# A change to a kernel

A Trainium2 kernel in raw Bass. Each change is traced through the code before it is run; then its result is given, and at the end why.

## The inputs

The reference program's inputs, by name, type and shape:

~~~text
L0_attn_hidden_states: float32 [2, 2048, 256]
L0_attn_Wq: float32 [256, 256]
L0_attn_bq: float32 [256]
L0_attn_Wk: float32 [256, 256]
L0_attn_bk: float32 [256]
L0_attn_Wv: float32 [256, 256]
L0_attn_bv: float32 [256]
L0_ffn_W_r: float32 [256, 256]
L0_ffn_W_k: float32 [256, 256]
L0_ffn_W_v: float32 [256, 256]
L0_ffn_mu_r: float32 [256]
L0_ffn_mu_k: float32 [256]
~~~

## The kernel

This version passes the check below. Parts that the changes do not touch are left out, as marked.

~~~python
from contextlib import ExitStack
import numpy as np
import concourse.bass as bass
from concourse import mybir
F32 = mybir.dt.float32
BF16 = mybir.dt.bfloat16
ALU = mybir.AluOpType
ACT = mybir.ActivationFunctionType
AX = mybir.AxisListType
BATCH, SEQ, DIM = 2, 2048, 256
HEADS, HEAD_DIM = 16, 16
PAIRS = HEAD_DIM // 2
P = 128
CHUNKS = DIM // P
TOK = 512
HALF = SEQ // 2
BLOCKS = SEQ // TOK
TILES = SEQ // P
TPB = TOK // P
ALL_HEADS = BATCH * HEADS
LAST = ALL_HEADS - 1
A_GROUPS = BATCH * BLOCKS
PARTS = 3
BANDS = [(a, c) for a in range(PARTS) for c in range(PARTS - a)]
LOADS = 2 * len(BANDS)
ROWS = len(BANDS) * HEAD_DIM
ROWS_M = ROWS + PARTS
VCOLS = 32
SCALE = float(HEAD_DIM) ** -0.5
EPS = 1e-5
DMA = 16
QUAD = 4
QUADS = ALL_HEADS // QUAD
QUAD_ROWS = QUAD * HEAD_DIM
QUAD_STEPS = 6
STACKS = 4
STAGES = 8
UNITS = TILES * BLOCKS
SCORE_BANKS = 3
PV_CREDIT = 2
RING_CREDIT = 2
MAX_UNITS = 2 * TILES
LEAD = 3
EARLY = 2 * LEAD
NEG_CYCLE = TILES - LEAD + 1
CTX_CYCLE = 2
CTX_BUFS = 4
TURN_CYCLES = (5, 7, 14)
R_CYCLE = 10
POOL_OUT = A_GROUPS - 2
EARLY_BLOCKS = len(TURN_CYCLES)
def projections():
    for b in range(BATCH):
        first = b * QUADS // BATCH
        yield from (("qk", first, n) for n in range(BLOCKS))
        yield from (("v", b, n) for n in range(TILES // 2))
        for g in range(first + 1, first + QUADS // BATCH):
            yield from (("qk", g, n) for n in range(BLOCKS))
WORK = list(projections())
BEFORE_MAXIMA = BLOCKS + TILES // 2
STORED = {(g, n): s for s, (g, n) in enumerate((g, n) for kind, g, n in WORK if kind == "qk" and g > 0)}
def period_ops(h):
    for kt in range(TILES):
        ops = []
        if kt == CTX_CYCLE and h > 0:
            ops.append(("ctx", h - 1, 0))
        if kt == NEG_CYCLE and h < LAST:
            ops.append(("neg", h + 1, 0))
        for u in (2 * kt + EARLY, 2 * kt + EARLY + 1):
            if u < MAX_UNITS:
                if h + 1 <= LAST:
                    ops.append(("max", h + 1, u))
                    if u == MAX_UNITS - 1:
                        ops.append(("cut", h + 1, 0))
            elif h + 2 <= LAST:
                ops.append(("max", h + 2, u - MAX_UNITS))
        yield ops
OPENING = [("max", 0, u) for u in range(MAX_UNITS)] + [("cut", 0, 0)]
OPENING += [("max", 1, 0), ("max", 1, 1), ("neg", 0, 0)] + [("max", 1, u) for u in range(2, EARLY)]
def ring_len(ops):
    return sum(kind != "cut" for kind, _, _ in ops)
RING_BASE = [ring_len(OPENING)]
NEG_READ = [ring_len(OPENING[:OPENING.index(("neg", 0, 0)) + 1])]
CTX_READ = []
for _h in range(ALL_HEADS):
    _ops = [op for ops in period_ops(_h) for op in ops]
    if _h > 0:
        CTX_READ.append(RING_BASE[_h] + ring_len(_ops[:_ops.index(("ctx", _h - 1, 0)) + 1]))
    if _h < LAST:
        NEG_READ.append(RING_BASE[_h] + ring_len(_ops[:_ops.index(("neg", _h + 1, 0)) + 1]))
    RING_BASE.append(RING_BASE[_h] + ring_len(_ops))
RING_TOTAL = RING_BASE[ALL_HEADS] + 1
CTX_READ.append(RING_TOTAL)
def stacked(h):
    return DMA * LOADS * (h // STACKS + 1 + (h % STACKS == 0))
def build(nc, x_tok, x_ch, w_qk, b_qk, w_v, b_v, w_rkv, mu, cos_t, sin_t, ident, ident_h, out):
    raw_d = nc.dram_tensor("qk_raw", (QUADS, P, SEQ), F32, kind="Internal").ap()
    with ExitStack() as ctx:
        def sb(name, shape, dt=F32):
            return ctx.enter_context(nc.sbuf_tensor(name, shape, dt))
        def pb(name, shape):
            return ctx.enter_context(nc.psum_tensor(name, shape, F32))
        def sem(name):
            return ctx.enter_context(nc.semaphore(name))
        v_all = sb("v_all", [P, ALL_HEADS, TILES, HEAD_DIM])
        xz = sb("xz", [P, BATCH * TILES * DIM])
        q_stack = sb("q_stack", [P, STACKS, SEQ], BF16)
        k_stack = sb("k_stack", [P, STACKS, SEQ], BF16)
        probs = sb("probs", [P, 2, BLOCKS, TOK])
        rope = sb("rope", [P, 7 * SEQ])
        ctx_ring = sb("ctx_ring", [P, CTX_BUFS, TILES, HEAD_DIM])
        ctx_turn = sb("ctx_turn", [P, TOK])
        id32 = sb("id32", [P, P])
        id16 = sb("id16", [P, P], BF16)
        w_qk_s = sb("w_qk_s", [P, CHUNKS, QUADS // BATCH * P])
        w_v_s = sb("w_v_s", [P, CHUNKS, DIM])
# ... lines 117 to 122 left out
        tile_max = sb("tile_max", [P, 2, TILES, 2])
        neg_max = sb("neg_max", [P, TILES])
        neg_rest = sb("neg_rest", [P, TILES])
        neg_cuts = sb("neg_cuts", [P, PARTS, TILES], BF16)
        neg_rows = sb("neg_rows", [P, P], BF16)
        zeros = sb("zeros", [P, TILES])
        eps_s = sb("eps_s", [P, TILES])
        minus_half = sb("minus_half", [P, TILES])
        recip = sb("recip", [P, TPB, BLOCKS])
        stats = sb("stats", [P, BATCH * TILES, 6])
        moments = sb("moments", [P, BATCH * TILES, 2])
        rstd = sb("rstd", [P, BATCH * TILES])
# ... lines 135 to 143 left out
        taken = [0]
        def cut(words):
            a = rope[:, taken[0]:taken[0] + words]
            taken[0] += words
            return a
# ... lines 149 to 157 left out
        relu = free[:, 6 * TPB * DIM:7 * TPB * DIM].rearrange("p (c t) -> p c t", c=CHUNKS)
        score_ps = [pb(f"score_ps{i}", [P, TOK]) for i in range(SCORE_BANKS)]
        ring_ps = [pb(f"ring_ps{i}", [P, 2 * TOK]) for i in range(2)]
        pv_ps = pb("pv_ps", [P, TOK])
        proj_ps = (*score_ps, pv_ps)
        turn_ps = ring_ps[RING_BASE[LAST] % 2]
        r_ps = ring_ps[(RING_BASE[LAST] + 1) % 2]
        value_ps = score_ps[0:2]
        key_ps = (score_ps[2], pv_ps)
        x_in = [sem(f"x_in{i}") for i in range(A_GROUPS)]
        w_first_in = sem("w_first_in")
# ... lines 169 to 187 left out
        ones_set = sem("ones_set")
        neg_in = [sem(f"neg_in{i}") for i in range(STACKS)]
        scores_ready = sem("scores_ready")
        exps_done = sem("exps_done")
        pv_done = sem("pv_done")
        pv_copied = sem("pv_copied")
        v_aug_ready = sem("v_aug_ready")
        ring_filled = sem("ring_filled")
        ring_freed = sem("ring_freed")
        neg_ready = sem("neg_ready")
        neg_step = sem("neg_step")
        neg_cut = sem("neg_cut")
        recip_ready = sem("recip_ready")
        x_tok_in = sem("x_tok_in")
        z_ready = sem("z_ready")
        c_in = sem("c_in")
        c_small = sem("c_small")
# ... lines 205 to 211 left out
        y_ch_ready = sem("y_ch_ready")
# ... lines 213 to 226 left out
        block = ctx.enter_context(nc.Block())
        def after(eng, signal, count):
            if count > 0:
                eng.wait_ge(signal, count)
        def half_of(i):
            return slice(i * HALF, (i + 1) * HALF)
        def z_tile(tile):
            return z_all[:, tile % TILES, tile // TILES, :]
        def z_block(n):
            t = n % BLOCKS * TPB
            return z_all[:, t:t + TPB, n // BLOCKS, :]
        @block.sync
        def _(sp):
            def load_x(n):
                b, t = n // BLOCKS, n % BLOCKS * TOK
                sp.dma_start(x_s[:, b, :, t:t + TOK], x_ch[:, :, n * TOK:(n + 1) * TOK].rearrange("c p t -> p c t"))\
                    .then_inc(x_in[n], DMA)
            def swap(n):
                sp.wait_ge(evacuated, n + 1)
                t = slice(n * TOK, (n + 1) * TOK)
                for e in range(2):
                    sp.dma_start(swapped[e::2, t], raw[1 - e::2, t]).then_inc(swap_in[n // 2], DMA)
            def load_part(h, part, t):
                buf, side, row = h % STACKS, h // QUAD % 2, h % QUAD * HEAD_DIM
# ... lines 251 to 260 left out
            def load_stacks(h):
                for part in range(PARTS):
                    yield from load_part(h, part, slice(0, SEQ))
            def store_raw(n):
                _, g, t = WORK[n]
                s = STORED[g, t]
                sp.wait_ge(evacuated, n + 1)
                sp.dma_start(raw_d[g, :, t * TOK:(t + 1) * TOK], stage[:, s % STAGES, :])\
                    .then_inc(stage_out[s % STAGES], DMA)
            def load_raw(g):
                for n in range(BLOCKS):
                    s = STORED[g, n]
                    sp.wait_ge(stage_out[s % STAGES], (s // STAGES + 1) * DMA)
                if g == 1:
                    sp.wait_ge(low_ready, 2)
                else:
                    sp.wait_ge(quad_ready, g - 1)
                sp.dma_start(raw, raw_d[g, :, :]).then_inc(raw_in, DMA)
                for e in range(2):
                    sp.dma_start(swapped[e::2, :], raw_d[g, 1 - e::2, :]).then_inc(raw_in, DMA)
            def load_neg(h):
                sp.wait_ge(ring_freed, RING_CREDIT + NEG_READ[h])
                for a in range(PARTS):
                    sp.dma_start(q_stack[ROWS + a:ROWS + a + 1, h % STACKS, :],
                                 neg_rows[a * TILES:(a + 1) * TILES, :]).then_inc(neg_in[h % STACKS], DMA)
            for n in range(BLOCKS):
                load_x(n)
            swap(0)
# ... lines 289 to 295 left out
            for i in range(2):
                for part, signal in enumerate((high_ready, mid_ready, low_ready)):
                    sp.wait_ge(signal, i + 1)
                    for _ in load_part(0, part, half_of(i)):
                        pass
# ... lines 301 to 308 left out
            load_neg(0)
            sp.wait_ge(evacuated, len(WORK))
            for b in range(BATCH):
                sp.dma_start(z_all[:, :, b, :], x_tok[b * SEQ:(b + 1) * SEQ, :].rearrange("(t p) d -> p t d", p=P))\
                    .then_inc(x_tok_in, DMA)
            sp.dma_start(w_rkv_s[:, :, :, :], w_rkv.rearrange("w (c p) n -> p w c n", p=P)).then_inc(c_in, DMA)
            sp.dma_start(mu_s[:, :, :], mu).then_inc(c_in, DMA)
            for h in range(LAST):
                load_neg(h + 1)
                if h % QUAD == 0 and 2 + h // QUAD < QUADS:
                    load_raw(2 + h // QUAD)
                if h + STACKS < ALL_HEADS:
                    sp.wait_ge(scores_ready, (h + 1) * UNITS)
                    sp.wait_ge(quad_ready, (h + STACKS) // QUAD)
                    for _ in load_stacks(h + STACKS):
                        pass
            out_t = out.rearrange("(t p) d -> p t d", p=P)
            for g in range(A_GROUPS):
                if g < POOL_OUT:
                    sp.wait_ge(out_ready, g + 1)
                else:
                    sp.wait_ge(last_ready, g + 1 - POOL_OUT)
                sp.dma_start(out_t[:, g * TPB:(g + 1) * TPB, :], z_block(g))\
                    .then_inc(out_done, DMA)
            sp.wait_ge(out_done, DMA * A_GROUPS)
        @block.tensor
        def _(pe):
            pe.sem_inc(pv_done, PV_CREDIT)
            def project(n):
# ... lines 338 to 351 left out
                else:
# ... lines 353 to 355 left out
                    for k in range(2):
                        t = (2 * i + k) * P
                        for c in range(CHUNKS):
                            mm = pe.matmul(bank[:, k * DIM:(k + 1) * DIM], x_s[:, a, c, t:t + P], w_v_s[:, c, :],
                                           start=c == 0, stop=c == CHUNKS - 1, skip_group_check=True)
                mm.then_inc(projected, 1)
            def maximum(k, h, unit):
                pe.wait_ge(ring_freed, k + 1)
                buf, qt, lo = h % STACKS, unit // 2, unit % 2 * 2 * TOK
                if unit == 0:
                    pe.wait_ge(stack_in[buf], stacked(h))
                for c in range(2):
                    for g in range(0, P, VCOLS):
                        mm = pe.matmul(ring_ps[k % 2][g:g + VCOLS, c * TOK:(c + 1) * TOK],
                                       q_stack[0:ROWS, buf, qt * P + g:qt * P + g + VCOLS],
                                       k_stack[0:ROWS, buf, lo + c * TOK:lo + (c + 1) * TOK], start=True, stop=True)
                    if c:
                        mm.then_inc(ring_filled, 1)
                    yield
            def negatives(k, h):
                pe.wait_ge(neg_cut, h + 1)
                pe.wait_ge(ring_freed, k + 1)
                rows = neg_cuts[:, :, :].rearrange("p a t -> p (a t)")
                for g in range(0, PARTS * TILES, VCOLS):
                    top = min(g + VCOLS, PARTS * TILES)
                    mm = pe.matmul(ring_ps[k % 2][g:top, 0:P], rows[:, g:top], id16[:, :], start=True, stop=True)
                mm.then_inc(ring_filled, 1)
                yield
            def context(k, h):
                pe.wait_ge(pv_copied, h + 1)
                pe.wait_ge(ring_freed, k + 1)
                slot = turn_ps if h == LAST else ring_ps[k % 2]
                for c in range(TPB):
                    mm = pe.transpose(slot[:, c * P:(c + 1) * P], ctx_turn[:, c * P:(c + 1) * P], id32[:, :])
                mm.then_inc(ring_filled, 1)
                yield
            def ring_ops(ops, k):
                for kind, h, unit in ops:
                    if kind == "cut":
                        continue
                    if kind == "max":
                        yield from maximum(k, h, unit)
                    elif kind == "neg":
                        yield from negatives(k, h)
                    else:
                        yield from context(k, h)
                    k += 1
            def pv(h, kt):
                for j in range(BLOCKS):
                    pe.wait_ge(exps_done, SCORE_BANKS + h * UNITS + kt * BLOCKS + j + 1)
                    mm = pe.matmul(pv_ps[j * VCOLS:(j + 1) * VCOLS, :], v_aug[:, h % 2, kt, :],
                                   probs[:, kt % 2, j, :], start=kt == 0, stop=kt == TILES - 1,
                                   skip_group_check=True)
                mm.then_inc(pv_done, 1)
            def turn(n):
                pe.wait_ge(y_ready, n + 1)
                after(pe, y_ch_ready, n)
                for c in range(CHUNKS):
                    for q in range(TPB):
                        mm = pe.transpose(turn_ps[:, c * TOK + q * P:c * TOK + (q + 1) * P],
                                          y_blk[:, n % 4, q, c * P:(c + 1) * P], id32[:, :])
                        if (c, q) == (CHUNKS - 1, TPB - 1):
                            mm.then_inc(y_turned, 1)
                        yield
            def project_r(n):
                pe.wait_ge(mixed_ready, n + 1)
                after(pe, gate_ready, n)
                for q in range(TPB):
                    for c in range(CHUNKS):
                        mm = pe.matmul(r_ps[:, q * DIM:(q + 1) * DIM], mixed[:, n % 2, 0, c, q * P:(q + 1) * P],
                                       w_rkv_s[:, 0, c, :], start=c == 0, stop=c == CHUNKS - 1,
                                       skip_group_check=True)
                        if (q, c) == (TPB - 1, CHUNKS - 1):
                            mm.then_inc(r_ready, 1)
                        yield
            def beside(kt):
                if kt == TURN_CYCLES[0]:
                    pe.wait_ge(ring_freed, RING_CREDIT + RING_TOTAL - 1)
                    return turn(0)
                if kt in TURN_CYCLES:
                    return turn(TURN_CYCLES.index(kt))
                if kt == R_CYCLE:
                    return project_r(0)
                return None
            def period(h):
                k = RING_BASE[h]
                stage_c = iter(())
                pe.wait_ge(neg_in[h % STACKS], (h // STACKS + 1) * PARTS * DMA)
                for kt, ops in enumerate(period_ops(h)):
                    work = ring_ops(ops, k)
                    k += ring_len(ops)
                    for j in range(BLOCKS):
                        n = h * UNITS + kt * BLOCKS + j
                        pe.wait_ge(exps_done, n + 1)
                        for g in range(0, P, VCOLS):
                            mm = pe.matmul(score_ps[n % SCORE_BANKS][g:g + VCOLS, :],
                                           k_stack[0:ROWS_M, h % STACKS, kt * P + g:kt * P + g + VCOLS],
                                           q_stack[0:ROWS_M, h % STACKS, j * TOK:(j + 1) * TOK],
                                           start=True, stop=True)
                        mm.then_inc(scores_ready, 1)
                        next(work, None)
                        if h == LAST:
                            if j == 0:
                                stage_c = beside(kt) or stage_c
                            if not R_CYCLE <= kt < TURN_CYCLES[-1] or j % 2:
                                next(stage_c, None)
                    for _ in work:
                        pass
                    if kt == 0:
                        if h > 0:
                            pv(h - 1, TILES - 1)
                    else:
                        if kt == 1:
                            pe.wait_ge(v_aug_ready, h + 1)
                            after(pe, pv_copied, h)
                        pv(h, kt - 1)
                for _ in stage_c:
                    pass
            n = 0
            while n < BEFORE_MAXIMA:
# ... lines 476 to 486 left out
            for h in range(ALL_HEADS):
                if h == LAST:
                    pe.wait_ge(c_in, 2 * DMA)
                period(h)
            pv(LAST, TILES - 1)
            pe.wait_ge(y_ch_ready, EARLY_BLOCKS)
            for _ in ring_ops([("ctx", LAST, 0)], RING_TOTAL - 1):
                pass
            def value(n):
                pe.wait_ge(key_ready, n + 1)
                after(pe, gated_ready, 2 * n)
                for q in range(TPB):
                    for c in range(CHUNKS):
                        mm = pe.matmul(value_ps[q // 2][:, q % 2 * DIM:(q % 2 + 1) * DIM],
                                       key_act[:, n % 2, c, q * P:(q + 1) * P], w_rkv_s[:, 2, c, :],
                                       start=c == 0, stop=c == CHUNKS - 1, skip_group_check=True)
                    if q % 2:
                        mm.then_inc(kv_ready, 1)
            def project_key(n):
                pe.wait_ge(mixed_ready, n + 1)
                after(pe, relu_ready, n)
                for m, o in enumerate(key_ps):
                    for c in range(CHUNKS):
                        mm = pe.matmul(o[:, :], w_rkv_s[:, 1, c, m * P:(m + 1) * P], mixed[:, n % 2, 1, c, :],
                                       start=c == 0, stop=c == CHUNKS - 1)
                mm.then_inc(k_ready, 1)
            project_key(0)
            pe.wait_ge(ring_freed, RING_CREDIT + RING_TOTAL)
            for n in range(1, A_GROUPS):
                if EARLY_BLOCKS <= n + 1 < A_GROUPS:
                    for _ in turn(n + 1):
                        pass
                if n + 1 < A_GROUPS:
# ... lines 520 to 530 left out
        def _(act):
# ... lines 532 to 562 left out
            def cut_high(i):
                act.wait_ge(rot_ready, i + 1)
                act.activation(cuts[:, 0, 0, half_of(i)], raw[:, half_of(i)], ACT.Copy).then_inc(high_ready, 1)
            def cut_mid(i):
                act.wait_ge(rest_ready, i + 1)
                act.activation(cuts[:, 0, 1, half_of(i)], raw[:, half_of(i)], ACT.Copy).then_inc(mid_ready, 1)
# ... lines 569 to 578 left out
            for s in range(STAGES):
                act.wait_ge(stage_out[s], len(range(s, len(STORED), STAGES)) * DMA)
            act.sem_inc(exps_done, SCORE_BANKS)
            def period(h):
                for kt in range(TILES):
                    if kt == 1 and h > 0:
                        copy_pv(h)
                    act.wait_ge(pv_done, h * TILES + kt + 1)
                    for j in range(BLOCKS):
                        n = h * UNITS + kt * BLOCKS + j
                        act.wait_ge(scores_ready, n + 1)
                        act.activation(probs[:, kt % 2, j, :], score_ps[n % SCORE_BANKS][:, :], ACT.Exp,
                                       scale=SCALE).then_inc(exps_done, 1)
            def copy_pv(h):
                act.wait_ge(pv_done, PV_CREDIT + h * TILES)
                if h > 1:
                    act.wait_ge(recip_ready, h)
                act.copy(ctx_turn[:, :], pv_ps[:, :]).then_inc(pv_copied, 1)
            for h in range(ALL_HEADS):
                period(h)
            copy_pv(ALL_HEADS)
            def take_turned(n):
                act.wait_ge(y_turned, n + 1)
                after(act, mixed_ready, n)
                for c in range(CHUNKS):
                    ins = act.copy(y_ch[:, n % 2, c, 1:TOK + 1], turn_ps[:, c * TOK:(c + 1) * TOK])
                ins.then_inc(y_ch_ready, 1)
                act.wait_ge(edge_ready, n + 1)
                act.wait_ge(y_ch_ready, n + 1)
                for w in range(2):
                    for c in range(CHUNKS):
                        ins = act.mul(prev_part[:, w, c, :], y_ch[:, n % 2, c, 0:TOK], mu_c[:, w, c:c + 1])
                ins.then_inc(prev_ready, 1)
            def sigmoid(n):
                act.wait_ge(r_ready, n + 1)
                after(act, gated_ready, 2 * (n - 1))
                act.activation(gate[:, n % 2].rearrange("p t d -> p (t d)"), r_ps[:, :], ACT.Sigmoid)\
                    .then_inc(gate_ready, 1)
            def take_key(n):
                act.wait_ge(k_ready, n + 1)
                after(act, key_ready, n)
                for c, o in enumerate(key_ps):
                    ins = act.activation(relu[:, c, :], o[:, :], ACT.Relu)
                ins.then_inc(relu_ready, 1)
# ... lines 623 to 633 left out
        def _(pool):
            pool.memset(k_stack[ROWS:ROWS_M, :, :], 1.0).then_inc(ones_set, 1)
            pool.wait_ge(ones_set, 1)
            pool.memset(zeros[:, :], 0.0)
            pool.memset(eps_s[:, :], EPS)
            pool.memset(minus_half[:, :], -0.5)
            pool.memset(v_aug[:, :, :, HEAD_DIM + 1:VCOLS], 0.0)
            pool.memset(v_aug[:, :, :, HEAD_DIM:HEAD_DIM + 1], 1.0).then_inc(ones_set, 1)
            pool.wait_ge(ones_set, 2)
            def lay_v(h):
                if h > 1:
                    pool.wait_ge(pv_done, PV_CREDIT + (h - 1) * TILES)
                d = h % HEADS * HEAD_DIM
                pool.tensor_tensor(v_aug[:, h % 2, :, 0:HEAD_DIM], v_all[:, h],
                                   b_v_s[:, d:d + HEAD_DIM].unsqueeze(1).broadcast_to([P, TILES, HEAD_DIM]), ALU.add)\
                    .then_inc(v_aug_ready, 1)
            def cut_maxima(h):
                pool.wait_ge(neg_ready, h + 1)
                pool.tensor_tensor(neg_cuts[:, 0, :], neg_max[:, :], zeros[:, :], ALU.add).then_inc(neg_step, 1)
                pool.wait_ge(neg_step, h * 3 + 1)
                pool.tensor_tensor(neg_rest[:, :], neg_max[:, :], neg_cuts[:, 0, :], ALU.subtract).then_inc(neg_step, 1)
                pool.wait_ge(neg_step, h * 3 + 2)
                pool.tensor_tensor(neg_cuts[:, 1, :], neg_rest[:, :], zeros[:, :], ALU.add).then_inc(neg_step, 1)
                pool.wait_ge(neg_step, h * 3 + 3)
                pool.tensor_tensor(neg_cuts[:, 2, :], neg_rest[:, :], neg_cuts[:, 1, :], ALU.subtract)\
                    .then_inc(neg_cut, 1)
            def add_context(h):
                pool.wait_ge(ring_freed, RING_CREDIT + CTX_READ[h])
                z = z_heads[:, :, h, :]
                pool.tensor_tensor(z, z, ctx_ring[:, h % CTX_BUFS], ALU.add).then_inc(z_ready, 1)
            def turn_quad(g):
                pool.wait_ge(raw_in, 3 * g * DMA)
                pool.tensor_tensor(raw, raw, cos_s, ALU.mult).then_inc(quad_step, 1)
                pool.tensor_tensor(swapped, swapped, sin_s, ALU.mult).then_inc(quad_step, 1)
            def cut_quad_high(g):
                base = (g - 1) * QUAD_STEPS
                pool.wait_ge(quad_step, base + 2)
                pool.tensor_tensor(raw, raw, swapped, ALU.add).then_inc(quad_step, 1)
                if g > 1:
                    for b in range(STACKS):
                        pool.wait_ge(stack_in[b], stacked((g - 2) * QUAD + b))
                pool.wait_ge(quad_step, base + 3)
                pool.tensor_copy(cuts[:, g % 2, 0, :], raw).then_inc(quad_step, 1)
            def cut_quad_mid(g):
                base = (g - 1) * QUAD_STEPS
                pool.wait_ge(quad_step, base + 4)
                pool.tensor_tensor(raw, raw, cuts[:, g % 2, 0, :], ALU.subtract).then_inc(quad_step, 1)
                pool.wait_ge(quad_step, base + 5)
                pool.tensor_copy(cuts[:, g % 2, 1, :], raw).then_inc(quad_step, 1)
            def cut_quad_low(g):
                pool.wait_ge(quad_step, g * QUAD_STEPS)
                pool.tensor_tensor(cuts[:, g % 2, 2, :], raw, cuts[:, g % 2, 1, :], ALU.subtract).then_inc(quad_ready, 1)
# ... lines 686 to 715 left out
            def inverse(dst, lo, hi, count, signal):
                pool.wait_ge(moments_ready, count)
                pool.tensor_tensor(dst[:, lo:hi], moments[:, lo:hi, 1], eps_s[:, 0:hi - lo], ALU.add).then_inc(eps_added, 1)
                eps_count[0] += 1
                pool.wait_ge(eps_added, eps_count[0])
                pool.tensor_tensor(dst[:, lo:hi], dst[:, lo:hi], minus_half[:, 0:hi - lo], ALU.pow).then_inc(signal, 1)
# ... lines 722 to 734 left out
        def _(dve):
            def turn_half(i):
                t = half_of(i)
                dve.wait_ge(tables_in[i], 2 * DMA)
                dve.wait_ge(swap_in[i], 4 * DMA)
                dve.wait_ge(evacuated, 2 * (i + 1))
                dve.tensor_tensor(raw[:, t], raw[:, t], cos_s[:, t], ALU.mult)
                dve.tensor_tensor(swapped[:, t], swapped[:, t], sin_s[:, t], ALU.mult).then_inc(products, 1)
                dve.wait_ge(products, i + 1)
                dve.tensor_tensor(raw[:, t], raw[:, t], swapped[:, t], ALU.add).then_inc(rot_ready, 1)
            def cut_rest(i):
                t = half_of(i)
                dve.wait_ge(high_ready, i + 1)
                dve.tensor_tensor(raw[:, t], raw[:, t], cuts[:, 0, 0, t], ALU.subtract).then_inc(rest_ready, 1)
            def cut_low(i):
                t = half_of(i)
                dve.wait_ge(mid_ready, i + 1)
                dve.tensor_tensor(cuts[:, 0, 2, t], raw[:, t], cuts[:, 0, 1, t], ALU.subtract).then_inc(low_ready, 1)
            dve.sem_inc(recip_ready, 1)
            dve.sem_inc(ring_freed, RING_CREDIT)
            turn_half(0)
            cut_rest(0)
# ... lines 757 to 760 left out
            def ring_reads(ops, k):
                for kind, h, unit in ops:
                    if kind == "cut":
                        dve.wait_ge(ring_freed, RING_CREDIT + k)
                        dve.tensor_reduce(neg_max[:, :], tile_max[:, h % 2], AX.X, ALU.max, negate=True)\
                            .then_inc(neg_ready, 1)
                        continue
                    slot = turn_ps if (kind, h) == ("ctx", LAST) else ring_ps[k % 2]
                    dve.wait_ge(ring_filled, k + 1)
                    if kind == "max":
                        if unit == 0:
                            after(dve, neg_ready, h - 1)
                        dve.reduce_max(tile_max[:, h % 2, unit // 2, unit % 2:unit % 2 + 1], slot[:, :], AX.X)\
                            .then_inc(ring_freed, 1)
                    elif kind == "neg":
                        if h > 0:
                            prev = h - 1
                            dve.wait_ge(neg_in[prev % STACKS], (prev // STACKS + 1) * PARTS * DMA)
                        dve.tensor_copy(neg_rows[0:PARTS * TILES, :], slot[0:PARTS * TILES, 0:P])\
                            .then_inc(ring_freed, 1)
                    else:
                        dve.wait_ge(ring_freed, RING_CREDIT + k)
                        turned = slot[:, 0:TOK].rearrange("p (c j v) -> p c j v", c=TPB, j=BLOCKS)
                        dve.reciprocal(recip[:, :, :], turned[:, :, :, HEAD_DIM]).then_inc(recip_ready, 1)
                        dve.wait_ge(recip_ready, h + 2)
                        after(dve, z_ready, h - CTX_BUFS + 1)
                        o = ctx_ring[:, h % CTX_BUFS].rearrange("p (j c) d -> p c j d", c=TPB)
                        dve.tensor_tensor(o, turned[:, :, :, 0:HEAD_DIM],
                                          recip[:, :, :].unsqueeze(3).broadcast_to([P, TPB, BLOCKS, HEAD_DIM]), ALU.mult)\
                            .then_inc(ring_freed, 1)
                    k += 1
            stat_count = [0]
            def tile_stats(tiles):
                base = stat_count[0]
                stat_count[0] += len(tiles)
                for n, tile in enumerate([*tiles, None]):
                    if tile is not None:
                        dve.bn_stats(stats[:, tile, :], z_tile(tile)).then_inc(stat_step, 1)
                    if n:
                        dve.wait_ge(stat_step, base + n)
                        dve.bn_aggr(moments[:, tiles[n - 1], :], stats[:, tiles[n - 1], :]).then_inc(moments_ready, 1)
            def normalise(n):
                after(dve, y_turned, n - 1)
                for q in range(TPB):
                    tile = n * TPB + q
                    ins = dve.tensor_scalar(y_blk[:, n % 4, q, :], z_tile(tile), moments[:, tile, 0:1],
                                            rstd[:, tile:tile + 1], ALU.subtract, ALU.mult)
                ins.then_inc(y_ready, 1)
            def edge(n):
                if n % BLOCKS == 0:
                    after(dve, prev_ready, n - 1)
                    dve.memset(y_ch[:, n % 2, :, 0:1], 0.0).then_inc(edge_ready, 1)
                else:
                    dve.wait_ge(y_ch_ready, n)
                    dve.tensor_copy(y_ch[:, n % 2, :, 0:1], y_ch[:, (n + 1) % 2, :, TOK:TOK + 1])\
                        .then_inc(edge_ready, 1)
            def take_turned(n):
                dve.wait_ge(y_turned, n + 1)
                after(dve, mixed_ready, n - 1)
                for c in range(CHUNKS):
                    ins = dve.tensor_copy(y_ch[:, n % 2, c, 1:TOK + 1], turn_ps[:, c * TOK:(c + 1) * TOK])
                ins.then_inc(y_ch_ready, 1)
                dve.wait_ge(edge_ready, n + 1)
                dve.wait_ge(y_ch_ready, n + 1)
                after(dve, mixed_ready, n)
                for w in range(2):
                    for c in range(CHUNKS):
                        ins = dve.tensor_scalar(prev_part[:, w, c, :], y_ch[:, n % 2, c, 0:TOK], mu_c[:, w, c:c + 1],
                                                None, ALU.mult)
                ins.then_inc(prev_ready, 1)
            def mix(n):
                dve.wait_ge(prev_ready, n + 1)
                after(dve, k_ready, n - 1)
                for w in range(2):
                    for c in range(CHUNKS):
                        ins = dve.scalar_tensor_tensor(mixed[:, n % 2, w, c, :], y_ch[:, n % 2, c, 1:TOK + 1],
                                                       mu_s[:, w, c:c + 1], prev_part[:, w, c, :],
                                                       ALU.mult, ALU.add)
                ins.then_inc(mixed_ready, 1)
            def square(n):
                dve.wait_ge(relu_ready, n + 1)
                after(dve, kv_ready, 2 * (n - 1))
                dve.tensor_tensor(key_act[:, n % 2], relu, relu, ALU.mult).then_inc(key_ready, 1)
            def finish(n, half):
                t = slice(2 * half, 2 * half + 2)
                dve.wait_ge(kv_ready, 2 * n + half + 1)
                dve.wait_ge(gate_ready, n + 1)
                dve.tensor_tensor(gated[:, t].rearrange("p t d -> p (t d)"), value_ps[half][:, :],
                                  gate[:, n % 2, t].rearrange("p t d -> p (t d)"), ALU.mult).then_inc(gated_ready, 1)
                dve.wait_ge(gated_ready, 2 * n + half + 1)
                dve.tensor_tensor(z_block(n)[:, t], gated[:, t], y_blk[:, n % 4, t], ALU.add).then_inc(z2_ready, 1)
            def block_stats(n, half):
                dve.wait_ge(z2_ready, 2 * n + half + 1)
                tile_stats(range(n * TPB + 2 * half, n * TPB + 2 * half + 2))
            def period(h):
                k = RING_BASE[h]
                for ops in period_ops(h):
                    ring_reads(ops, k)
                    k += ring_len(ops)
# ... lines 860 to 862 left out
            dve.wait_ge(c_in, 2 * DMA)
            dve.tensor_scalar(mu_c[:, :, :], mu_s[:, :, :], -1.0, 1.0, ALU.mult, ALU.add).then_inc(c_small, 1)
            dve.wait_ge(z_ready, HEADS)
            tile_stats(range(TILES))
            period(LAST)
# ... lines 868 to 874 left out
                if n < 2:
                    mix(n)
                    normalise(n + 2)
            ring_reads([("ctx", LAST, 0)], RING_TOTAL - 1)
            dve.wait_ge(z_ready, ALL_HEADS)
            tile_stats(range(TILES, TILES + TILES // 2))
            square(0)
# ... lines 882 to 908 left out
def rotary_tables():
    inv = np.power(np.float32(10000.0), np.float32(-2.0) * np.arange(PAIRS, dtype=np.float32) / np.float32(HEAD_DIM))
    ang = np.arange(SEQ, dtype=np.float32)[None, :] * inv.astype(np.float32)[:, None]
    cos, sin = np.cos(ang).astype(np.float32), np.sin(ang).astype(np.float32)
    return (np.tile(np.repeat(cos, 2, axis=0), (P // HEAD_DIM, 1)),
            np.tile(np.stack([-sin, sin], axis=1).reshape(HEAD_DIM, SEQ), (P // HEAD_DIM, 1)))
def kernel(**inputs):
# ... lines 916 to 939 left out
    args = [nc.dram_tensor(n, a.shape, mybir.dt.from_np(a.dtype), kind="ExternalInput").ap()
            for n, a in arrays.items()]
    out = nc.dram_tensor("out", (BATCH * SEQ, DIM), F32, kind="ExternalOutput").ap()
# ... lines 943 to 946 left out
~~~

## The check

Each version is built for the chip and then run in the instruction-level simulator with its race detector on. The run must end, and the outputs must be finite and agree with the reference within bounds. A version can fail by a data race, a semaphore race, a deadlock, NaN or inf, wrong values, a read of memory that it has not written, or a refusal by the build. The simulator fills memory that was never written with NaN and refuses most reads of bytes that still belong to an earlier tile.

## Change 1, to the kernel above

~~~diff
--- before.py
+++ after.py
@@ -43,8 +43,7 @@
 LEAD = 3
 EARLY = 2 * LEAD
 NEG_CYCLE = TILES - LEAD + 1
-CTX_CYCLE = 2
-CTX_BUFS = 4
+CTX_BUFS = 2
 TURN_CYCLES = (5, 7, 14)
 R_CYCLE = 10
 POOL_OUT = A_GROUPS - 2
@@ -62,10 +61,6 @@
 def period_ops(h):
     for kt in range(TILES):
         ops = []
-        if kt == CTX_CYCLE and h > 0:
-            ops.append(("ctx", h - 1, 0))
-        if kt == NEG_CYCLE and h < LAST:
-            ops.append(("neg", h + 1, 0))
         for u in (2 * kt + EARLY, 2 * kt + EARLY + 1):
             if u < MAX_UNITS:
                 if h + 1 <= LAST:
@@ -74,23 +69,22 @@
                         ops.append(("cut", h + 1, 0))
             elif h + 2 <= LAST:
                 ops.append(("max", h + 2, u - MAX_UNITS))
+        if h > 0 and kt < 2:
+            ops.append((("turn", "recip")[kt], h - 1, 0))
         yield ops
 OPENING = [("max", 0, u) for u in range(MAX_UNITS)] + [("cut", 0, 0)]
 OPENING += [("max", 1, 0), ("max", 1, 1), ("neg", 0, 0)] + [("max", 1, u) for u in range(2, EARLY)]
 def ring_len(ops):
-    return sum(kind != "cut" for kind, _, _ in ops)
+    return sum(kind in ("max", "neg") for kind, _, _ in ops)
 RING_BASE = [ring_len(OPENING)]
-NEG_READ = [ring_len(OPENING[:OPENING.index(("neg", 0, 0)) + 1])]
-CTX_READ = []
+FIRST_NEG_READ = ring_len(OPENING[:OPENING.index(("neg", 0, 0)) + 1])
 for _h in range(ALL_HEADS):
-    _ops = [op for ops in period_ops(_h) for op in ops]
-    if _h > 0:
-        CTX_READ.append(RING_BASE[_h] + ring_len(_ops[:_ops.index(("ctx", _h - 1, 0)) + 1]))
-    if _h < LAST:
-        NEG_READ.append(RING_BASE[_h] + ring_len(_ops[:_ops.index(("neg", _h + 1, 0)) + 1]))
-    RING_BASE.append(RING_BASE[_h] + ring_len(_ops))
-RING_TOTAL = RING_BASE[ALL_HEADS] + 1
-CTX_READ.append(RING_TOTAL)
+    RING_BASE.append(RING_BASE[_h] + sum(ring_len(_ops) for _ops in period_ops(_h)))
+RING_TOTAL = RING_BASE[ALL_HEADS]
+def item(h, kt, j):
+    return h * UNITS + kt * BLOCKS + j + h + (kt >= NEG_CYCLE and h < LAST)
+def neg_item(h):
+    return item(h - 1, NEG_CYCLE, 0) - 1
 def stacked(h):
     return DMA * LOADS * (h // STACKS + 1 + (h % STACKS == 0))
 def build(nc, x_tok, x_ch, w_qk, b_qk, w_v, b_v, w_rkv, mu, cos_t, sin_t, ident, ident_h, out):
@@ -108,8 +102,8 @@
         k_stack = sb("k_stack", [P, STACKS, SEQ], BF16)
         probs = sb("probs", [P, 2, BLOCKS, TOK])
         rope = sb("rope", [P, 7 * SEQ])
-        ctx_ring = sb("ctx_ring", [P, CTX_BUFS, TILES, HEAD_DIM])
-        ctx_turn = sb("ctx_turn", [P, TOK])
+        ctx_turn = sb("ctx_turn", [P, CTX_BUFS, TILES, VCOLS])
+        ctx_part = sb("ctx_part", [P, TILES, HEAD_DIM])
         id32 = sb("id32", [P, P])
         id16 = sb("id16", [P, P], BF16)
         w_qk_s = sb("w_qk_s", [P, CHUNKS, QUADS // BATCH * P])
@@ -128,7 +122,7 @@
         zeros = sb("zeros", [P, TILES])
         eps_s = sb("eps_s", [P, TILES])
         minus_half = sb("minus_half", [P, TILES])
-        recip = sb("recip", [P, TPB, BLOCKS])
+        recip = sb("recip", [P, CTX_BUFS, TILES])
         stats = sb("stats", [P, BATCH * TILES, 6])
         moments = sb("moments", [P, BATCH * TILES, 2])
         rstd = sb("rstd", [P, BATCH * TILES])
@@ -160,8 +154,7 @@
         ring_ps = [pb(f"ring_ps{i}", [P, 2 * TOK]) for i in range(2)]
         pv_ps = pb("pv_ps", [P, TOK])
         proj_ps = (*score_ps, pv_ps)
-        turn_ps = ring_ps[RING_BASE[LAST] % 2]
-        r_ps = ring_ps[(RING_BASE[LAST] + 1) % 2]
+        turn_ps, r_ps = ring_ps
         value_ps = score_ps[0:2]
         key_ps = (score_ps[2], pv_ps)
         x_in = [sem(f"x_in{i}") for i in range(A_GROUPS)]
@@ -190,14 +183,16 @@
         scores_ready = sem("scores_ready")
         exps_done = sem("exps_done")
         pv_done = sem("pv_done")
-        pv_copied = sem("pv_copied")
+        pv_turned = sem("pv_turned")
         v_aug_ready = sem("v_aug_ready")
         ring_filled = sem("ring_filled")
         ring_freed = sem("ring_freed")
         neg_ready = sem("neg_ready")
         neg_step = sem("neg_step")
         neg_cut = sem("neg_cut")
+        neg_rows_ready = sem("neg_rows_ready")
         recip_ready = sem("recip_ready")
+        ctx_ready = sem("ctx_ready")
         x_tok_in = sem("x_tok_in")
         z_ready = sem("z_ready")
         c_in = sem("c_in")
@@ -279,10 +274,9 @@
                 for e in range(2):
                     sp.dma_start(swapped[e::2, :], raw_d[g, 1 - e::2, :]).then_inc(raw_in, DMA)
             def load_neg(h):
-                sp.wait_ge(ring_freed, RING_CREDIT + NEG_READ[h])
-                for a in range(PARTS):
-                    sp.dma_start(q_stack[ROWS + a:ROWS + a + 1, h % STACKS, :],
-                                 neg_rows[a * TILES:(a + 1) * TILES, :]).then_inc(neg_in[h % STACKS], DMA)
+                sp.wait_ge(neg_rows_ready, h + 1)
+                sp.dma_start(q_stack[ROWS:ROWS_M, h % STACKS, :], neg_rows[0:PARTS * TILES, :])\
+                    .then_inc(neg_in[h % STACKS], DMA)
             for n in range(BLOCKS):
                 load_x(n)
             swap(0)
@@ -318,7 +312,7 @@
                 if h % QUAD == 0 and 2 + h // QUAD < QUADS:
                     load_raw(2 + h // QUAD)
                 if h + STACKS < ALL_HEADS:
-                    sp.wait_ge(scores_ready, (h + 1) * UNITS)
+                    sp.wait_ge(scores_ready, item(h, TILES - 1, BLOCKS - 1) + 1)
                     sp.wait_ge(quad_ready, (h + STACKS) // QUAD)
                     for _ in load_stacks(h + STACKS):
                         pass
@@ -372,37 +366,26 @@
                     if c:
                         mm.then_inc(ring_filled, 1)
                     yield
-            def negatives(k, h):
+            def negatives(h, bank):
                 pe.wait_ge(neg_cut, h + 1)
-                pe.wait_ge(ring_freed, k + 1)
                 rows = neg_cuts[:, :, :].rearrange("p a t -> p (a t)")
                 for g in range(0, PARTS * TILES, VCOLS):
                     top = min(g + VCOLS, PARTS * TILES)
-                    mm = pe.matmul(ring_ps[k % 2][g:top, 0:P], rows[:, g:top], id16[:, :], start=True, stop=True)
-                mm.then_inc(ring_filled, 1)
-                yield
-            def context(k, h):
-                pe.wait_ge(pv_copied, h + 1)
-                pe.wait_ge(ring_freed, k + 1)
-                slot = turn_ps if h == LAST else ring_ps[k % 2]
-                for c in range(TPB):
-                    mm = pe.transpose(slot[:, c * P:(c + 1) * P], ctx_turn[:, c * P:(c + 1) * P], id32[:, :])
-                mm.then_inc(ring_filled, 1)
-                yield
+                    mm = pe.matmul(bank[g:top, 0:P], rows[:, g:top], id16[:, :], start=True, stop=True)
+                return mm
             def ring_ops(ops, k):
                 for kind, h, unit in ops:
-                    if kind == "cut":
-                        continue
                     if kind == "max":
                         yield from maximum(k, h, unit)
+                        k += 1
                     elif kind == "neg":
-                        yield from negatives(k, h)
-                    else:
-                        yield from context(k, h)
-                    k += 1
+                        pe.wait_ge(ring_freed, k + 1)
+                        negatives(h, ring_ps[k % 2]).then_inc(ring_filled, 1)
+                        k += 1
+                        yield
             def pv(h, kt):
                 for j in range(BLOCKS):
-                    pe.wait_ge(exps_done, SCORE_BANKS + h * UNITS + kt * BLOCKS + j + 1)
+                    pe.wait_ge(exps_done, SCORE_BANKS + item(h, kt, j) + 1)
                     mm = pe.matmul(pv_ps[j * VCOLS:(j + 1) * VCOLS, :], v_aug[:, h % 2, kt, :],
                                    probs[:, kt % 2, j, :], start=kt == 0, stop=kt == TILES - 1,
                                    skip_group_check=True)
@@ -430,7 +413,7 @@
                         yield
             def beside(kt):
                 if kt == TURN_CYCLES[0]:
-                    pe.wait_ge(ring_freed, RING_CREDIT + RING_TOTAL - 1)
+                    pe.wait_ge(ring_freed, RING_CREDIT + RING_TOTAL)
                     return turn(0)
                 if kt in TURN_CYCLES:
                     return turn(TURN_CYCLES.index(kt))
@@ -440,17 +423,22 @@
             def period(h):
                 k = RING_BASE[h]
                 stage_c = iter(())
-                pe.wait_ge(neg_in[h % STACKS], (h // STACKS + 1) * PARTS * DMA)
+                pe.wait_ge(neg_in[h % STACKS], (h // STACKS + 1) * DMA)
                 for kt, ops in enumerate(period_ops(h)):
                     work = ring_ops(ops, k)
                     k += ring_len(ops)
+                    if kt == NEG_CYCLE and h < LAST:
+                        n = neg_item(h + 1)
+                        pe.wait_ge(exps_done, n + 1)
+                        negatives(h + 1, score_ps[n % SCORE_BANKS]).then_inc(scores_ready, 1)
                     for j in range(BLOCKS):
-                        n = h * UNITS + kt * BLOCKS + j
+                        n = item(h, kt, j)
+                        queries = q_stack[0:ROWS_M, h % STACKS, :].rearrange("r (c j t) -> r j c t", j=BLOCKS, t=VCOLS)
                         pe.wait_ge(exps_done, n + 1)
                         for g in range(0, P, VCOLS):
                             mm = pe.matmul(score_ps[n % SCORE_BANKS][g:g + VCOLS, :],
                                            k_stack[0:ROWS_M, h % STACKS, kt * P + g:kt * P + g + VCOLS],
-                                           q_stack[0:ROWS_M, h % STACKS, j * TOK:(j + 1) * TOK],
+                                           queries[:, j],
                                            start=True, stop=True)
                         mm.then_inc(scores_ready, 1)
                         next(work, None)
@@ -467,7 +455,7 @@
                     else:
                         if kt == 1:
                             pe.wait_ge(v_aug_ready, h + 1)
-                            after(pe, pv_copied, h)
+                            after(pe, pv_turned, h)
                         pv(h, kt - 1)
                 for _ in stage_c:
                     pass
@@ -489,9 +477,6 @@
                     pe.wait_ge(c_in, 2 * DMA)
                 period(h)
             pv(LAST, TILES - 1)
-            pe.wait_ge(y_ch_ready, EARLY_BLOCKS)
-            for _ in ring_ops([("ctx", LAST, 0)], RING_TOTAL - 1):
-                pass
             def value(n):
                 pe.wait_ge(key_ready, n + 1)
                 after(pe, gated_ready, 2 * n)
@@ -510,8 +495,8 @@
                         mm = pe.matmul(o[:, :], w_rkv_s[:, 1, c, m * P:(m + 1) * P], mixed[:, n % 2, 1, c, :],
                                        start=c == 0, stop=c == CHUNKS - 1)
                 mm.then_inc(k_ready, 1)
+            pe.wait_ge(pv_turned, ALL_HEADS)
             project_key(0)
-            pe.wait_ge(ring_freed, RING_CREDIT + RING_TOTAL)
             for n in range(1, A_GROUPS):
                 if EARLY_BLOCKS <= n + 1 < A_GROUPS:
                     for _ in turn(n + 1):
@@ -581,22 +566,23 @@
             act.sem_inc(exps_done, SCORE_BANKS)
             def period(h):
                 for kt in range(TILES):
-                    if kt == 1 and h > 0:
-                        copy_pv(h)
+                    if kt == NEG_CYCLE and h < LAST:
+                        copy_neg(h + 1)
                     act.wait_ge(pv_done, h * TILES + kt + 1)
                     for j in range(BLOCKS):
-                        n = h * UNITS + kt * BLOCKS + j
+                        n = item(h, kt, j)
                         act.wait_ge(scores_ready, n + 1)
                         act.activation(probs[:, kt % 2, j, :], score_ps[n % SCORE_BANKS][:, :], ACT.Exp,
                                        scale=SCALE).then_inc(exps_done, 1)
-            def copy_pv(h):
-                act.wait_ge(pv_done, PV_CREDIT + h * TILES)
-                if h > 1:
-                    act.wait_ge(recip_ready, h)
-                act.copy(ctx_turn[:, :], pv_ps[:, :]).then_inc(pv_copied, 1)
+            def copy_neg(h):
+                n = neg_item(h)
+                act.wait_ge(scores_ready, n + 1)
+                act.wait_ge(neg_in[(h - 1) % STACKS], ((h - 1) // STACKS + 1) * DMA)
+                act.copy(neg_rows[0:PARTS * TILES, :], score_ps[n % SCORE_BANKS][0:PARTS * TILES, 0:P])\
+                    .then_inc(neg_rows_ready, 1)
+                act.sem_inc(exps_done, 1)
             for h in range(ALL_HEADS):
                 period(h)
-            copy_pv(ALL_HEADS)
             def take_turned(n):
                 act.wait_ge(y_turned, n + 1)
                 after(act, mixed_ready, n)
@@ -658,9 +644,13 @@
                 pool.tensor_tensor(neg_cuts[:, 2, :], neg_rest[:, :], neg_cuts[:, 1, :], ALU.subtract)\
                     .then_inc(neg_cut, 1)
             def add_context(h):
-                pool.wait_ge(ring_freed, RING_CREDIT + CTX_READ[h])
+                pool.wait_ge(recip_ready, h + 1)
+                pool.tensor_tensor(ctx_part[:, :, :], ctx_turn[:, h % CTX_BUFS, :, 0:HEAD_DIM],
+                                   recip[:, h % CTX_BUFS].unsqueeze(2).broadcast_to([P, TILES, HEAD_DIM]), ALU.mult)\
+                    .then_inc(ctx_ready, 1)
+                pool.wait_ge(ctx_ready, h + 1)
                 z = z_heads[:, :, h, :]
-                pool.tensor_tensor(z, z, ctx_ring[:, h % CTX_BUFS], ALU.add).then_inc(z_ready, 1)
+                pool.tensor_tensor(z, z, ctx_part[:, :, :], ALU.add).then_inc(z_ready, 1)
             def turn_quad(g):
                 pool.wait_ge(raw_in, 3 * g * DMA)
                 pool.tensor_tensor(raw, raw, cos_s, ALU.mult).then_inc(quad_step, 1)
@@ -750,7 +740,6 @@
                 t = half_of(i)
                 dve.wait_ge(mid_ready, i + 1)
                 dve.tensor_tensor(cuts[:, 0, 2, t], raw[:, t], cuts[:, 0, 1, t], ALU.subtract).then_inc(low_ready, 1)
-            dve.sem_inc(recip_ready, 1)
             dve.sem_inc(ring_freed, RING_CREDIT)
             turn_half(0)
             cut_rest(0)
@@ -764,31 +753,30 @@
                         dve.wait_ge(ring_freed, RING_CREDIT + k)
                         dve.tensor_reduce(neg_max[:, :], tile_max[:, h % 2], AX.X, ALU.max, negate=True)\
                             .then_inc(neg_ready, 1)
-                        continue
-                    slot = turn_ps if (kind, h) == ("ctx", LAST) else ring_ps[k % 2]
-                    dve.wait_ge(ring_filled, k + 1)
-                    if kind == "max":
-                        if unit == 0:
-                            after(dve, neg_ready, h - 1)
-                        dve.reduce_max(tile_max[:, h % 2, unit // 2, unit % 2:unit % 2 + 1], slot[:, :], AX.X)\
-                            .then_inc(ring_freed, 1)
-                    elif kind == "neg":
-                        if h > 0:
-                            prev = h - 1
-                            dve.wait_ge(neg_in[prev % STACKS], (prev // STACKS + 1) * PARTS * DMA)
-                        dve.tensor_copy(neg_rows[0:PARTS * TILES, :], slot[0:PARTS * TILES, 0:P])\
-                            .then_inc(ring_freed, 1)
+                    elif kind == "turn":
+                        turn_context(h)
+                    elif kind == "recip":
+                        invert_sums(h)
                     else:
-                        dve.wait_ge(ring_freed, RING_CREDIT + k)
-                        turned = slot[:, 0:TOK].rearrange("p (c j v) -> p c j v", c=TPB, j=BLOCKS)
-                        dve.reciprocal(recip[:, :, :], turned[:, :, :, HEAD_DIM]).then_inc(recip_ready, 1)
-                        dve.wait_ge(recip_ready, h + 2)
-                        after(dve, z_ready, h - CTX_BUFS + 1)
-                        o = ctx_ring[:, h % CTX_BUFS].rearrange("p (j c) d -> p c j d", c=TPB)
-                        dve.tensor_tensor(o, turned[:, :, :, 0:HEAD_DIM],
-                                          recip[:, :, :].unsqueeze(3).broadcast_to([P, TPB, BLOCKS, HEAD_DIM]), ALU.mult)\
-                            .then_inc(ring_freed, 1)
-                    k += 1
+                        slot = ring_ps[k % 2]
+                        dve.wait_ge(ring_filled, k + 1)
+                        k += 1
+                        if kind == "max":
+                            if unit == 0:
+                                after(dve, neg_ready, h - 1)
+                            dve.reduce_max(tile_max[:, h % 2, unit // 2, unit % 2:unit % 2 + 1], slot[:, :], AX.X)\
+                                .then_inc(ring_freed, 1)
+                        else:
+                            dve.tensor_copy(neg_rows[0:PARTS * TILES, :], slot[0:PARTS * TILES, 0:P])\
+                                .then_inc(neg_rows_ready, 1)
+                            dve.sem_inc(ring_freed, 1)
+            def turn_context(h):
+                dve.wait_ge(pv_done, PV_CREDIT + (h + 1) * TILES)
+                after(dve, ctx_ready, h - CTX_BUFS + 1)
+                dve.transpose(ctx_turn[:, h % CTX_BUFS].rearrange("p c v -> p (c v)"), pv_ps[:, :]).then_inc(pv_turned, 1)
+            def invert_sums(h):
+                dve.wait_ge(pv_turned, h + 1)
+                dve.reciprocal(recip[:, h % CTX_BUFS], ctx_turn[:, h % CTX_BUFS, :, HEAD_DIM]).then_inc(recip_ready, 1)
             stat_count = [0]
             def tile_stats(tiles):
                 base = stat_count[0]
@@ -875,7 +863,8 @@
                 if n < 2:
                     mix(n)
                     normalise(n + 2)
-            ring_reads([("ctx", LAST, 0)], RING_TOTAL - 1)
+            turn_context(LAST)
+            invert_sums(LAST)
             dve.wait_ge(z_ready, ALL_HEADS)
             tile_stats(range(TILES, TILES + TILES // 2))
             square(0)
~~~

### Trace

1. Hunks in order.
   - Constants: `CTX_CYCLE` removed, `CTX_BUFS = 2`.
   - `period_ops`: "ctx" and "neg" leave; "turn" at kt 0 and "recip" at kt 1 enter.
   - `ring_len` counts "max" and "neg" only; `item` and `neg_item` renumber the score stream.
   - Buffers: `ctx_turn` becomes [P,2,16,32], `ctx_part` is new, `recip` becomes [P,2,16]; `turn_ps, r_ps = ring_ps`.
   - Semaphores: `pv_turned`, `neg_rows_ready`, `ctx_ready` are new.
   - SP: `load_neg` is one DMA; the `scores_ready` wait uses `item`.
   - PE: `negatives` goes into a score bank, queries are permuted, and the tail waits on `pv_turned`.
   - ACT: `copy_neg` replaces `copy_pv`.
   - Pool: `add_context` multiplies, then adds.
   - DVE: `turn_context` and `invert_sums` replace the ring context.

2. Do the permuted queries match the block transpose? `"r (c j t) -> r j c t"` with j=4, t=32 gives c=16. Column c*32+t of bank group j is token c*128+j*32+t. `pv_ps` holds value v of that token at partition j*32+v. A VectorE transpose works on 32×32 blocks, as the Trainium skill's VectorE page states, so token (c, j*32+t) lands at partition j*32+t, column c*32+v. `ctx_turn[:, buf, c, v]` is therefore tile c, row p, the layout of `z_heads`. Column 16 holds the sum of the ones column. All 32 columns of `v_aug` are set by the memsets and `lay_v`, so nothing unwritten is read.

3. Does the numbering agree? item(0,13,3)=55, neg_item(1)=item(0,14,0)-1=56, item(0,14,0)=57, item(0,15,3)=64, item(1,0,0)=65. Head 15: item(15,0,0)=975=15*65. Head 31: item(31,15,3)=1984+60+3+31=2078, with no extra. PE and ACT both place the negatives before kt 14, so the numbers are consecutive on both sides.

4. `load_neg`: source [48,128] and destination [3,2048] both hold 6144 elements, in the order part, tile, column. The old DMA already paired [16,128] with [1,2048]. Each head now adds 16 to `neg_in`, and both waits use `(h // STACKS + 1) * DMA`. Head 4 in slot 0 waits for 32.

5. Can `neg_rows_ready` be met by the wrong increment? DVE gives the first, ACT the later ones. `copy_neg(1)` waits `neg_in[0]` for 16, and that comes after `load_neg(0)`, which waited for 1. The increments are serial. The same wait protects `neg_rows` from being overwritten during its DMA.

6. Does the neg step deadlock? DVE reaches "cut" at kt 12 (2*12+7=31). PE has filled those maxima before kt 14 and waits `neg_cut` there. Pool needs only `neg_ready` inside `cut_maxima`; its surrounding schedule is left out. No cycle shows in the printed lines.

7. Does the pv turn deadlock? DVE at kt 0 of period h reads two maxima, then waits `PV_CREDIT + h * TILES` for head h-1. PE issues `pv(h-1, 15)` after the kt 0 work. At kt 1 PE can fill both ring slots, since DVE freed the kt 0 ones before the turn, and only then waits `pv_turned` for h. pv(h,0) cannot overwrite `pv_ps` early, because that wait precedes it.

8. Context buffers. `after(dve, ctx_ready, h - 1)` protects `ctx_turn[h%2]` and `recip[h%2]` from the reader of head h-2. `invert_sums` waits `pv_turned`, and Pool waits `recip_ready` and then `ctx_ready`. Question: `ctx_part` is rewritten by head h+1 after head h's add reads it, on one engine. In the middle heads `cut_maxima` waits on later Pool increments; before head 31 the deciding schedule is left out. This is a weak suspicion.

9. Space: the old buffers took 4096+2048+64 bytes, the new ones 4096+1024+128, so the total shrinks. A VectorE PSUM read with SBUF output is legal, and Pool touches SBUF only.

10. Tail. Period 31 makes no maxima, so `RING_CREDIT + RING_TOTAL` is reachable at kt 5, after which both ring tensors are free. `project_key(0)` writes `score_ps[2]` and `pv_ps`; `pv(LAST, 15)` waited for the exps and `pv_turned` for 32 covers the transpose. The removed `y_ch_ready` wait served only the context write into `turn_ps`, which is gone.

11. What frees the score bank of the negatives? `act.copy(neg_rows..., score_ps[n % SCORE_BANKS]...)` increments `neg_rows_ready` on completion. The bank is released by a separate `act.sem_inc(exps_done, 1)`. No `act.wait_ge(neg_rows_ready, ...)` lies between. The Trainium skill's PSUM page classes semaphore operations as sequencer instructions, which wait for earlier instructions to be dispatched, not completed.

12. Follow it with h=0. n=56 uses bank 56%3=2. PE item 59, at kt 14 j=2, uses bank 2 and waits `exps_done` for 60, that is credit 3 plus the 57 increments of items 0 to 56. Item 56's increment is the bare one. If it fires while the copy reads bank 2, PE's matmuls for item 59 write partitions 0 to 127 of bank 2 during the read. `neg_rows_ready` orders only SP, and PE sees `neg_in[1]` only in the next period. Nothing else orders this pair.

13. Can the early increment also stand in for item 55's exp? PE item 58, bank 1, waits for 59, needing 56 increments. With the bare one early, item 55's exp of bank 1 may still be reading. This is the same fault, with a semaphore side.

14. The DVE twin: `dve.tensor_copy(neg_rows...)` followed by `dve.sem_inc(ring_freed, 1)`, in the opening. PE's maximum two slots later waits on that count and writes the same `ring_ps`. The old code attached `ring_freed` to the copy. Earlier bare increments, such as `dve.sem_inc(ring_freed, RING_CREDIT)`, hand out initial credit and do not serve as a visible release of a preceding read. How the simulator orders a bare increment is not printed.

15. Weighing. Layout, counts, waits and the tail hold. The remaining fault is the release by a bare increment: the ring bank in the opening comes first, then the score banks every head. If the increment is taken as unordered with the preceding copy, a PSUM data race is the likely first report, with a semaphore race as the alternative. If the simulator completes it in order, the version likely passes. The forecast leans to the race, with real doubt.

Verdict before the run: it fails with a data race (chance of passing: 46 in 100).

### Result

The version failed with a semaphore race.

~~~text
SemaphoreRace: DVE (I-30778) increments semaphore 151:ring_freed from 36 to 37 and is not ordered after PE (I-1265)'s wait for it >= 36, which can be met by DVE (I-30775) (incremented it to 36) and also by this update: on hardware the wait may pass after either.
~~~

## Trying a fix

Step 14 names it. `maximum` at k=35 waits for 36, which the read of k=33 supplies. The bare release of k=34 makes 37, unordered after that read or wait. Each release needs a completion wait on `neg_rows_ready`, including step 11's `exps_done` twin.

~~~diff
--- before.py
+++ after.py
@@ -581,4 +581,5 @@
                 act.copy(neg_rows[0:PARTS * TILES, :], score_ps[n % SCORE_BANKS][0:PARTS * TILES, 0:P])\
                     .then_inc(neg_rows_ready, 1)
+                act.wait_ge(neg_rows_ready, h + 1)
                 act.sem_inc(exps_done, 1)
             for h in range(ALL_HEADS):
@@ -770,4 +771,5 @@
                             dve.tensor_copy(neg_rows[0:PARTS * TILES, :], slot[0:PARTS * TILES, 0:P])\
                                 .then_inc(neg_rows_ready, 1)
+                            dve.wait_ge(neg_rows_ready, h + 1)
                             dve.sem_inc(ring_freed, 1)
             def turn_context(h):
~~~

Each bare increment now follows its completed copy, and therefore the engine's earlier reads and increments. The count `h + 1` is 1 on DVE and 2 upward on ACT. Each wait depends only on the copy just issued, so it adds no cycle. The main risk is a fault hidden behind this one, such as the left-out Pool schedule with two context buffers; otherwise a pass is expected. Chance of passing: 83 in 100.

The patched version passed the check.

The pass confirms that the two waits together remove the reported race without a deadlock in the simulator; the patched version was not run on a chip. The patch cures the fault and keeps the change whole. The ACT hunk was not tested alone, and no run reported `exps_done`. The printed lines show no further release of this kind.

## Why change 1 failed

For a wait for at least a count, an uncounted increment is safe when it is ordered after the wait or after the increments counted; this one followed neither. The Trainium skill's PSUM page says why the order is missing: an increment attached to an engine instruction fires on its completion, while a bare one waits only for earlier instructions to be dispatched. Before the change, `ring_freed` was attached to the copy. By that page a chip could overwrite `ring_ps[1]` during the read of k=33 (not run).

The trace in hindsight. Step 15 chose a data race although step 13 had already described a count met by the wrong increment. Step 14 looked at another wait than the reported one: "PE's maximum two slots later waits on that count" is k=36, waiting for 37. That is true of the code, but the wait in the message is k=35's. Running step 13's arithmetic on the ring would have shown it: credit 2 plus the 33 reads up to k=32 gives 35, and an early bare increment gives 36.

Step 14 also closed with "How the simulator orders a bare increment is not printed", leaving a possible pass open, while the PSUM page used in step 11 already denies completion order. A wait that two unordered increments can meet is a semaphore race in the message's terms, so that class was the better forecast.

The ACT twin of steps 11 to 13 stands by the same rule, though no run reported it. In the patched version `act.wait_ge(neg_rows_ready, h + 1)` closes it.

To carry over. When an increment moves off a compute instruction into a separate `sem_inc` on the same engine, look at the wait that it is meant to meet and at the waits for lower values: the bare increment may help to meet any of them before earlier instructions complete. It is safe for a lower wait if it is ordered after that wait or after the increments that the wait counts; otherwise, if it can meet that wait in place of a counted increment, it is a semaphore race, whether or not a memory race is reported. For the wait that does count it, the increment must also come after the copy completes, which the attached form or a completion wait gives.
